# A change to a kernel

A Trainium2 kernel in Tile for eight cores. Each change is traced through the code before it is run; then its result is given, and at the end why.

## The inputs

From the reference program:

~~~python
kernel_name = 'mk_conv_seq_d1_conv_nchw512_r2_6f6ea7'
_drawn_inputs = setup_float32
def setup_float32(seed: int=0):
    np.random.seed(seed)
    _w = jnp.asarray
    def _rec_inputs():
        import jax
        import jax.numpy as jnp
        _gk = jax.random.key(0)
        x = 7.22e-05 + 1 * jax.random.normal(jax.random.fold_in(_gk, 1), (4, 256, 32, 32), jnp.float32)
        return x
    x = _rec_inputs()
    def _L0_conv_setup():
        import jax, jax.numpy as jnp
        import numpy as np
        N_HEADS = 4
        N_GROUPS = 32
        EPS = 1e-05
        def _group_norm(x, w, b):
            bsz, c, h, wd = x.shape
            xg = x.reshape(bsz, N_GROUPS, c // N_GROUPS, h, wd)
            mean = xg.mean(axis=(2, 3, 4), keepdims=True)
            var = xg.var(axis=(2, 3, 4), keepdims=True)
            xg = (xg - mean) * jax.lax.rsqrt(var + EPS)
            x = xg.reshape(bsz, c, h, wd)
            return x * w[None, :, None, None] + b[None, :, None, None]
        def _conv1x1(x, w, b):
            return jnp.einsum('bchw,oc->bohw', x, w) + b[None, :, None, None]
        key = jax.random.key(0)
        ks = jax.random.split(key, 6)
        c = 256
        x = jax.random.normal(ks[0], (4, c, 32, 32), dtype=jnp.float32)
        s = 1.0 / np.sqrt(c)
        wq = jax.random.normal(ks[1], (c, c), dtype=jnp.float32) * s
        wk = jax.random.normal(ks[2], (c, c), dtype=jnp.float32) * s
        wv = jax.random.normal(ks[3], (c, c), dtype=jnp.float32) * s
        wp = jax.random.normal(ks[4], (c, c), dtype=jnp.float32) * s
        zeros = jnp.zeros((c,), dtype=jnp.float32)
        return {'x': x, 'gn_w': jnp.ones((c,), dtype=jnp.float32), 'gn_b': zeros, 'wq': wq, 'bq': zeros, 'wk': wk, 'bk': zeros, 'wv': wv, 'bv': zeros, 'wp': wp, 'bp': zeros}
    _L0_conv_all = _L0_conv_setup()
    _L0_conv_in = {k: v for k, v in _L0_conv_all.items() if k in ('gn_w', 'gn_b', 'wq', 'bq', 'wk', 'bk', 'wv', 'bv', 'wp', 'bp')}
    del _L0_conv_all
    return {'x': x, 'L0_conv_gn_w': _L0_conv_in['gn_w'], 'L0_conv_gn_b': _L0_conv_in['gn_b'], 'L0_conv_wq': _L0_conv_in['wq'], 'L0_conv_bq': _L0_conv_in['bq'], 'L0_conv_wk': _L0_conv_in['wk'], 'L0_conv_bk': _L0_conv_in['bk'], 'L0_conv_wv': _L0_conv_in['wv'], 'L0_conv_bv': _L0_conv_in['bv'], 'L0_conv_wp': _L0_conv_in['wp'], 'L0_conv_bp': _L0_conv_in['bp']}
def setup_float32(seed=0):
    import zlib
    import numpy as np
    out = dict(_drawn_inputs(seed))
    spreads = {'L0_conv_gn_w': (1.0, 0.2),
     'L0_conv_gn_b': (0.0, 0.1),
     'L0_conv_bq': (0.0, 0.8),
     'L0_conv_bk': (0.0, 0.8),
     'L0_conv_bv': (0.0, 0.1),
     'L0_conv_bp': (0.0, 0.1)}
    factors = {}
    for name, (base, spread) in spreads.items():
        noise = np.random.default_rng([zlib.crc32(name.encode()), seed]).standard_normal(out[name].shape)
        drawn = base * np.exp(spread * noise) if base else spread * noise
        out[name] = jnp.asarray(drawn.astype(out[name].dtype))
    for name, factor in factors.items():
        out[name] = (out[name] * factor).astype(out[name].dtype)
    return out
def setup_inputs():
    return {k: jnp.asarray(v).astype(jnp.bfloat16) for k, v in setup_float32(0).items()}
~~~

## The kernel

This version passes the check below.

~~~python
import concourse.bass as bass
import concourse.mybir as mybir
from concourse.libnrt import PhysicalAddress, get_dma_mask_from_physical, logical_to_physical_core_id
BF = mybir.dt.bfloat16
F32 = mybir.dt.float32
AF = mybir.ActivationFunctionType
ALU = mybir.AluOpType
ET = mybir.EngineType
C = 256
T = 1024
NB = 4
ORDER = [("p", 0), ("p", 1), ("p", 2), ("o", 0), ("p", 3), ("o", 1), ("o", 2), ("o", 3)]
EPS = 1e-5
def input_shard_spec():
    return {
        "x": (("core_a", "core_b"), None, None, None),
        "L0_conv_wq": ("hbm", None),
        "L0_conv_wk": ("hbm", None),
        "L0_conv_wv": ("hbm", None),
        "L0_conv_bq": ("hbm",),
        "L0_conv_bk": ("hbm",),
        "L0_conv_bv": ("hbm",),
    }
def kernel(tc, ins, outs):
    nc = tc.nc
    x = ins["x"][:, :, :, :].rearrange("b (ct p) h w -> (b ct) p (h w)", p=128)
    out_v = outs[0][:, :, :, :].rearrange("b (ct p) h w -> p (b ct) (h w)", p=128)
    from contextlib import ExitStack
    with ExitStack() as st:
        cp = st.enter_context(tc.tile_pool(name="cp", bufs=1))
        ep = st.enter_context(tc.tile_pool(name="ep", bufs=6))
        pp = st.enter_context(tc.tile_pool(name="pp", bufs=4))
        sp = st.enter_context(tc.tile_pool(name="spsum", bufs=3, space=bass.MemoryType.PSUM))
        mp = st.enter_context(tc.tile_pool(name="mpsum", bufs=2, space=bass.MemoryType.PSUM))
        pieces = [(i, 0, 2) for i in range(NB - 1)] + [(NB - 1, 0, 1), (NB - 1, 1, 2)]
        recv = [cp.tile([128, 4, c1 - c0, 256], BF, name=f"recv{i}_{c0}") for i, c0, c1 in pieces]
        arecv = [cp.tile([128, 2, 128], BF, name=f"arecv{k}") for k in range(2)]
        cc = st.enter_context(
            tc.collective(replica_groups=[list(range(8))], shared_outs=[a[:] for a in arecv] + [r[:] for r in recv], sems=2 + len(pieces))
        )
        st.enter_context(tc.manual_schedule(engines={ET.PE, ET.Activation, ET.DVE}))
        mine = nc.tensor.partition_id() % 2
        theirs = 1 - mine
        xt = cp.tile([128, 2, T], BF, name="xt")
        vrow = cp.tile([6, 128], BF, name="vrow")
        vrow2 = cp.tile([3, 128], BF, name="vrow2")
        wn = {n: cp.tile([128, C], BF, name=n + "_n") for n in ("wq", "wk", "wv")}
        wpn = cp.tile([128, 2, C], BF, name="wp_n")
        def ld_x(eng, ct, hh):
            eng.dma_start(out=xt[:, ct, hh * 512 : hh * 512 + 512], in_=x[ct][:, hh * 512 : hh * 512 + 512])
        def ld_w(eng, n):
            eng.dma_start(out=wn[n][:], in_=ins["L0_conv_" + n][:, :])
        def ld_v(eng, n, r, k):
            eng.dma_start(out=vrow[r : r + k, :], in_=ins["L0_conv_" + n][:].rearrange("(k p) -> k p", p=128))
        def ld_v2(eng, n, r, k):
            eng.dma_start(out=vrow2[r : r + k, :], in_=ins["L0_conv_" + n][:].rearrange("(k p) -> k p", p=128))
        nc.scalar.preload_act_table(AF.Abs_reciprocal_sqrt)
        ld_x(nc.sync, 0, 0)
        ld_x(nc.scalar, 0, 1)
        ld_x(nc.sync, 1, 0)
        ld_x(nc.scalar, 1, 1)
        ld_w(nc.sync, "wk")
        ld_w(nc.sync, "wq")
        ld_w(nc.sync, "wv")
        ld_v(nc.sync, "bq", 4, 1)
        ld_v(nc.sync, "bk", 5, 1)
        nc.sync.dma_start(out=wpn[:], in_=ins["L0_conv_wp"][:, :].rearrange("(ot p) c -> p ot c", p=128))
        warm = cp.tile([128, 512], BF, name="warm")
        ident = cp.tile([128, 128], BF, name="ident")
        nc.vector.memset(ident[:], 1.0)
        gmat = cp.tile([128, 128], F32, name="gmat")
        nc.vector.memset(gmat[:], 0.125)
        nc.vector.memset(warm[:], 0.0)
        epsc = cp.tile([128, 1], F32, name="epsc")
        nc.vector.memset(epsc[:], EPS)
        nc.gpsimd.affine_select(out=ident[:], in_=ident[:], compare_op=ALU.is_equal, fill=0.0, base=0, pattern=[[-1, 128]], channel_multiplier=1)
        g3 = gmat[:].rearrange("p (g e) -> p g e", e=8)
        nc.gpsimd.affine_select(out=g3, in_=g3, compare_op=ALU.is_ge, fill=0.0, base=0, pattern=[[-8, 16], [0, 8]], channel_multiplier=1)
        nc.gpsimd.affine_select(out=g3, in_=g3, compare_op=ALU.is_ge, fill=0.0, base=7, pattern=[[8, 16], [0, 8]], channel_multiplier=-1)
        ld_v(nc.gpsimd, "gn_w", 0, 2)
        ld_v(nc.gpsimd, "gn_b", 2, 2)
        ld_v2(nc.gpsimd, "bv", 0, 1)
        ld_v2(nc.gpsimd, "bp", 1, 2)
        v_sb = cp.tile([128, 8, 2, 65], BF, name="v_sb")
        nc.gpsimd.memset(v_sb[:, :, :, 64:65], 1.0)
        wps = mp.tile([128, 512], F32, name="m")
        def spin(n, cols, off=0):
            for _ in range(n):
                nc.tensor.matmul(wps[:, 0:cols], lhsT=warm[:, 0:128], rhs=warm[:, 0:cols], start=True, stop=True)
        for off in (mine, theirs):
            nc.tensor.matmul(wps[:, 0:128], lhsT=warm[:, 0:128], rhs=warm[:, bass.ds(off * 128, 128)], start=True, stop=True)
        spin(5, 512)
        st6 = cp.tile([128, 3, 6], F32, name="st6")
        mv = cp.tile([128, 2], F32, name="mv")
        s2 = cp.tile([128, 2], F32, name="s2")
        sm = cp.tile([128, 2, 2], F32, name="sm")
        junk = cp.tile([128, 2, 512], BF, name="junk")
        nc.vector.bn_stats(out=st6[:, 0, :], in_=xt[:, 0, 0:512])
        nc.vector.bn_aggr(out=mv[:], in_=st6[:, 0, :])
        nc.scalar.activation(junk[:, 0, :], xt[:, 0, 512:1024], AF.Copy, scale=1.0 / 1024, accum_out=s2[:, 0:1])
        nc.scalar.activation(junk[:, 1, :], xt[:, 0, 512:1024], AF.Square, scale=1024.0**-0.5, accum_out=s2[:, 1:2])
        nc.vector.bn_stats(out=st6[:, 1, :], in_=xt[:, 1, 0:512])
        nc.vector.bn_stats(out=st6[:, 2, :], in_=xt[:, 1, 512:1024])
        half = cp.tile([128, 2], F32, name="half")
        nc.scalar.activation(half[:, 0:1], mv[:, 0:1], AF.Square, scale=0.5**0.5)
        nc.scalar.activation(half[:, 1:2], mv[:, 1:2], AF.Identity, scale=0.5, bias=half[:, 0:1])
        nc.scalar.activation(sm[:, 0, 0:1], mv[:, 0:1], AF.Identity, scale=0.5, bias=s2[:, 0:1])
        nc.scalar.activation(sm[:, 0, 1:2], half[:, 1:2], AF.Identity, bias=s2[:, 1:2])
        nc.vector.bn_aggr(out=sm[:, 1, :], in_=st6[:, 1:3, :].rearrange("p a b -> p (a b)"))
        nc.vector.scalar_tensor_tensor(out=sm[:, 1, 1:2], in0=sm[:, 1, 0:1], scalar=sm[:, 1, 0:1], in1=sm[:, 1, 1:2], op0=ALU.mult, op1=ALU.add)
        gps = mp.tile([128, 2, 2], F32, name="m")
        wT = sp.tile([128, 2, 3, 128], BF, name="s")
        for w, n in enumerate(("wk", "wq", "wv")):
            for ct in range(2):
                nc.tensor.transpose(wT[:, ct, w, :], wn[n][:, ct * 128 : ct * 128 + 128], ident[:])
        spin(1, 256)
        nc.tensor.matmul(gps[:].rearrange("p a b -> p (a b)"), lhsT=gmat[:], rhs=sm[:].rearrange("p a b -> p (a b)"), start=True, stop=True)
        vps = sp.tile([128, 6], BF, name="s")
        nc.tensor.transpose(vps[:], vrow[:], ident[0:6, 0:6])
        wr = cp.tile([128, 2, 3, 128], BF, name="wr")
        wt = cp.tile([128, 2, 3, 128], BF, name="wt")
        nvar = cp.tile([128, 2], F32, name="nvar")
        rstd = cp.tile([128, 2], F32, name="rstd")
        xn = [cp.tile([128, 2, 512], BF, name=f"xn{hh}") for hh in range(2)]
        vcol = cp.tile([128, 6], F32, name="vcol")
        vcol2 = cp.tile([128, 3], F32, name="vcol2")
        gbb = cp.tile([128, 2], BF, name="gbb")
        def centre(ct, hh):
            sl = slice(hh * 512, hh * 512 + 512)
            nc.vector.tensor_scalar(out=xn[hh][:, ct, :], in0=xt[:, ct, sl], scalar1=gps[:, ct, 0:1], scalar2=None, op0=ALU.subtract)
        for ct in range(2):
            nc.vector.tensor_scalar(out=nvar[:, ct : ct + 1], in0=gps[:, ct, 0:1], scalar1=gps[:, ct, 0:1], scalar2=gps[:, ct, 1:2], op0=ALU.mult, op1=ALU.subtract)
        nc.scalar.copy(wr[:], wT[:])
        nc.scalar.activation(rstd[:], nvar[:], AF.Abs_reciprocal_sqrt, scale=-1.0, bias=epsc[:])
        nc.scalar.copy(vcol[:], vps[:])
        nc.scalar.copy(gbb[:], vps[:, 2:4])
        nc.scalar.preload_act_table(AF.Exp)
        centre(0, 0)
        centre(1, 0)
        def scale_w(eng, ct, lo, hi):
            eng.tensor_scalar(out=wt[:, ct, lo:hi, :], in0=wr[:, ct, lo:hi, :], scalar1=rstd[:, ct : ct + 1], scalar2=vcol[:, ct : ct + 1], op0=ALU.mult, op1=ALU.mult)
        scale_w(nc.vector, 0, 0, 2)
        scale_w(nc.vector, 1, 0, 2)
        spin(20, 128)
        bps = mp.tile([128, 6], F32, name="m")
        for k, w in enumerate((1, 0, 2)):
            for ct in range(2):
                nc.tensor.matmul(bps[:, k : k + 1], lhsT=wr[:, ct, w, :], rhs=gbb[:, ct : ct + 1], start=(k == 0 and ct == 0), stop=(k == 2 and ct == 1), skip_group_check=True)
        bias = cp.tile([128, 3], F32, name="bias")
        nc.vector.tensor_tensor(out=bias[:, 0:2], in0=bps[:, 0:2], in1=vcol[:, 4:6], op=ALU.add)
        centre(0, 1)
        centre(1, 1)
        for ct in range(2):
            scale_w(nc.gpsimd, ct, 2, 3)
        k_sb = cp.tile([128, T], BF, name="k_sb")
        q_sb = cp.tile([128, 8, 128], BF, name="q_sb")
        def mm_k(ps, hh):
            for ct in range(2):
                nc.tensor.matmul(ps, lhsT=wt[:, ct, 0, :], rhs=xn[hh][:, ct, :], start=(ct == 0), stop=(ct == 1))
        def mm_q(ps, hh, which):
            for ct in range(2):
                xv = xn[hh][:, ct, :].rearrange("p (i r) -> p i r", r=256)
                nc.tensor.matmul(ps, lhsT=wt[:, ct, 1, :], rhs=xv[:, :, bass.ds(which * 128, 128)], start=(ct == 0), stop=(ct == 1))
        def ev_q(ps, b0, n):
            nc.vector.tensor_scalar(out=q_sb[:, b0 : b0 + n, :], in0=ps, scalar1=bias[:, 0:1], scalar2=None, op0=ALU.add)
        def mm_v(ps, hh, ts=range(4)):
            for t in ts:
                for ct in range(2):
                    nc.tensor.matmul(ps[:, t, :], lhsT=xn[hh][:, ct, t * 128 : t * 128 + 128], rhs=wt[:, ct, 2, :], start=(ct == 0), stop=(ct == 1))
        def ev_v(ps, t0):
            nc.vector.tensor_copy(v_sb[:, t0 : t0 + 4, :, 0:64], ps[:].rearrange("p t (h d) -> p t h d", d=64))
        s_t = {}
        e_t = {}
        av_t = {}
        def mm_s(n):
            b, g = n // 2, n % 2
            kind, i = ORDER[b]
            qb = i + NB * (kind == "o")
            s = s_t[n] = sp.tile([128, 2, 4, 128], F32, name="s")
            for t4 in range(4):
                t = 4 * g + t4
                for j in range(2):
                    nc.tensor.matmul(s[:, j, t4, :], lhsT=k_sb[64 * j : 64 * j + 64, t * 128 : t * 128 + 128], rhs=q_sb[64 * j : 64 * j + 64, qb, :], start=True, stop=True)
        def do_exp(n):
            e = e_t[n] = ep.tile([128, 2, 4, 128], BF, name="e")
            if n == 15:
                for lo, hi in ((0, 3), (3, 4)):
                    nc.scalar.activation(e[:, :, lo:hi], s_t[n][:, :, lo:hi], AF.Exp, scale=0.125)
            else:
                nc.scalar.activation(e[:], s_t[n][:], AF.Exp, scale=0.125)
        bank = {}
        def mm_av(n, k0=0, k1=4):
            b, g = n // 2, n % 2
            if b not in bank:
                bank[b] = mp.tile([128, 512], F32, name="m") if b < 7 else sp.tile([128, 512], F32, name="s")
            av = bank[b][:, 0:130].rearrange("p (j d) -> p j d", d=65)
            for t4 in range(k0, k1):
                for j in range(2):
                    nc.tensor.matmul(
                        av[:, j, :],
                        lhsT=e_t[n][:, j, t4, :],
                        rhs=v_sb[:, 4 * g + t4, j, :],
                        start=(g == 0 and t4 == 0 and j == 0),
                        stop=(g == 1 and t4 == 3 and j == 1),
                        skip_group_check=True,
                    )
        a_t = {}
        atp = cp.tile([128, NB, 128], BF, name="atp")
        ato = cp.tile([128, NB, 128], BF, name="ato")
        def norm(b):
            av = bank[b][:, 0:130].rearrange("p (j d) -> p j d", d=65)
            r = pp.tile([128, 2], F32, name="r")
            nc.vector.reciprocal(r[:], av[:, :, 64])
            a_t[b] = pp.tile([128, 2, 64], BF, name="a")
            nc.vector.tensor_tensor(out=a_t[b][:], in0=av[:, :, 0:64], in1=r[:].unsqueeze(2).to_broadcast([128, 2, 64]), op=ALU.mult)
        def transp(b):
            tps = bank[b][:, 128:256]
            nc.tensor.matmul(tps, lhsT=a_t[b][:].rearrange("p h d -> p (h d)"), rhs=ident[:], start=True, stop=True)
            kind, i = ORDER[b]
            dst = atp if kind == "p" else ato
            nc.vector.tensor_scalar(out=dst[:, i, :], in0=tps, scalar1=bias[:, 2:3], scalar2=None, op0=ALU.add)
        wpt = cp.tile([128, 2, 2, 128], BF, name="wpt")
        def wp_turn(b):
            ps = bank[b][:, 256:512].bitcast(BF).rearrange("p (a c) -> p a c", a=4)
            for k, off in enumerate((mine, theirs)):
                for ot in range(2):
                    nc.tensor.transpose(ps[:, 2 * k + ot, :], wpn[:, ot, bass.ds(off * 128, 128)], ident[:])
            return lambda: nc.vector.tensor_copy(wpt[:].rearrange("p a b c -> p (a b) c"), ps)
        def proj(i, b=None):
            if b is not None:
                ops = [bank[b][:, 256:384], bank[b][:, 384:512]]
            elif i == NB - 2:
                t = sp.tile([128, 512], F32, name="s")
                ops = [t[:, 0:128], t[:, 128:256]]
            else:
                ops = [mp.tile([128, 512], F32, name="m")[:, 0:128], sp.tile([128, 512], F32, name="s")[:, 0:128]]
            for k in range(b is not None, 3):
                for ot in range(2):
                    if k == 0:
                        xv = xt[:, ot, i * 256 : i * 256 + 256]
                        lhsT, rhs = ident[:], xv[:, bass.ds(mine * 128, 128)]
                        first = ot == 0 or i == NB - 1
                    elif k == 1:
                        lhsT, rhs = wpt[:, 1, ot, :], arecv[i // 2][:, i % 2, :]
                        first = False
                    else:
                        lhsT, rhs, first = wpt[:, 0, ot, :], ato[:, i, :], False
                    nc.tensor.matmul(ops[ot], lhsT=lhsT, rhs=rhs, start=first, stop=(k == 2), skip_group_check=True)
            if b is not None:
                return lambda: nc.vector.tensor_tensor(out=recv[i][:, 0, :, 0:128], in0=bank[b][:, 256:512].rearrange("p (o q) -> p o q", o=2), in1=xres[:, :, i, :], op=ALU.add)
            elif i == NB - 2:
                for ot in range(2):
                    nc.scalar.activation(recv[i][:, 0, ot, 0:128], ops[ot], AF.Identity, bias=vcol2[:, 1 + ot : 2 + ot])
            else:
                nc.scalar.activation(recv[i][:, 0, 0, 0:128], ops[0], AF.Identity, bias=vcol2[:, 1:2])
                nc.vector.tensor_scalar(out=recv[i + 1][:, 0, 0, 0:128], in0=ops[1], scalar1=vcol2[:, 2:3], scalar2=None, op0=ALU.add)
        pb = sp.tile([128, 2, 512], F32, name="s")
        pc = sp.tile([128, 2, 512], F32, name="s")
        q01 = sp.tile([128, 2, 128], F32, name="s")
        mm_k(pb[:, 0, :], 0)
        nc.scalar.activation(k_sb[:, 0:512], pb[:, 0, :], AF.Identity, bias=bias[:, 1:2])
        mm_q(q01[:], 0, theirs)
        ev_q(q01[:], 0, 2)
        nc.tensor.matmul(bps[:, 3:6], lhsT=vrow2[:], rhs=ident[0:3, 0:3], start=True, stop=True)
        nc.scalar.copy(vcol2[:], bps[:, 3:6])
        nc.scalar.activation(bias[:, 2:3], bps[:, 2:3], AF.Identity, bias=vcol2[:, 0:1])
        mm_k(pc[:, 0, :], 1)
        nc.vector.tensor_scalar(out=k_sb[:, 512:1024], in0=pc[:, 0, :], scalar1=bias[:, 1:2], scalar2=None, op0=ALU.add)
        q23 = mp.tile([128, 2, 128], F32, name="m")
        mm_q(q23[:], 1, theirs)
        ev_q(q23[:], 2, 2)
        mm_s(0)
        do_exp(0)
        va = mp.tile([128, 4, 128], F32, name="m")
        mm_v(va, 0, (0, 1))
        mm_s(1)
        do_exp(1)
        mm_v(va, 0, (2, 3))
        ev_v(va, 0)
        mm_s(2)
        vb = mp.tile([128, 4, 128], F32, name="m")
        mm_v(vb, 1)
        ev_v(vb, 4)
        mm_s(3)
        def own_q(hh, b):
            ps = bank[b][:, 256:512].rearrange("p (i q) -> p i q", i=2)
            mm_q(ps, hh, mine)
            return lambda: ev_q(ps, 4 + 2 * hh, 2)
        mine_p = nc.gpsimd.partition_id() % 2
        xres = cp.tile([128, 2, 2, 128], F32, name="xres")
        for ct in range(2):
            xv = xt[:, ct, 0:512].rearrange("p (i r) -> p i r", r=256)
            nc.gpsimd.tensor_scalar(out=xres[:, ct], in0=xv[:, :, bass.ds(mine_p * 128, 128)], scalar1=vcol2[:, 1 + ct : 2 + ct], scalar2=None, op0=ALU.add)
        def arms():
            for arm in tc.SwitchCoreId([ET.Pool, ET.SP], n=128):
                me, rank = int(arm) % 128, arm.logical % 8
                yield me, rank, [logical_to_physical_core_id(arm.logical - rank + r) for r in range(8)]
        def send(dst, src, sem, me, phys):
            a = PhysicalAddress.from_phys(phys)
            cc.remote_dma(dst, src, remote_sem=sem, pid=a.pnc, routing_id=a.rid, dma_engine_mask=get_dma_mask_from_physical(me, phys))
        def engines(src, dst):
            return bin(get_dma_mask_from_physical(src, dst)).count("1")
        def trade(k, me, rank, phys):
            other = phys[rank ^ 1]
            send(arecv[k][:], atp[:, 2 * k : 2 * k + 2, :], cc.sems[k], me, other)
            cc.wait_inc(cc.sems[k], engines(other, me), acquire=[arecv[k][:]])
        def gather(ks, me, rank, phys):
            for k in ks:
                i, c0, c1 = pieces[k]
                if rank:
                    for c in range(c1 - c0):
                        lo = 128 * (rank % 2)
                        send(recv[k][:, rank // 2, c, lo : lo + 128], recv[k][:, 0, c, 0:128], cc.sems[2 + k], me, phys[0])
                else:
                    cc.wait_inc(cc.sems[2 + k], (c1 - c0) * sum(engines(p, me) for p in phys[1:]), acquire=[recv[k][:]])
                    ov = out_v[:, :, i * 256 : i * 256 + 256].rearrange("p (b c) t -> p b c t", c=2)
                    nc.sync.dma_start(out=ov[:, :, c0:c1, :], in_=recv[k][:])
        for b in range(5):
            for n in (2 * b + 3, 2 * b + 4):
                if n > 3:
                    mm_s(n)
            for n in (2 * b + 2, 2 * b + 3):
                do_exp(n)
            if b:
                transp(b - 1)
            if b == 2:
                for arm in arms():
                    trade(0, *arm)
            mm_av(2 * b)
            mm_av(2 * b + 1)
            spare = {0: lambda: own_q(0, b), 1: lambda: own_q(1, b), 2: lambda: wp_turn(b), 4: lambda: proj(0, b)}.get(b)
            drain = spare() if spare else None
            norm(b)
            if drain:
                drain()
        mm_s(13)
        do_exp(12)
        do_exp(13)
        mm_av(10)
        transp(4)
        for arm in arms():
            gather([0], *arm)
            trade(1, *arm)
        mm_av(11)
        norm(5)
        mm_s(14)
        do_exp(14)
        mm_av(12)
        transp(5)
        mm_s(15)
        do_exp(15)
        drain = proj(1, 6)
        mm_av(13)
        norm(6)
        drain()
        mm_av(14)
        transp(6)
        mm_av(15, 0, 3)
        proj(2)
        mm_av(15, 3, 4)
        norm(7)
        transp(7)
        proj(3)
        for arm in arms():
            gather(range(1, len(pieces)), *arm)
~~~

## The check

Each version is built for the chip and then run in the instruction-level simulator with its race detector on. The run must end, and the outputs must be finite and agree with the reference within bounds. A version can fail by a data race, a semaphore race, a deadlock, NaN or inf, wrong values, a read of memory that it has not written, or a refusal by the build. The simulator fills memory that was never written with NaN and refuses most reads of bytes that still belong to an earlier tile. Tile gives a tile its slot at its first write; tiles of one tag take their slots in the order in which the code first writes them, while other ready work may be reordered; a deadlock over slots is found when the kernel is built.

## Change 1, to the kernel above

~~~diff
--- before.py
+++ after.py
@@ -11,6 +11,7 @@
 NB = 4
 ORDER = [("p", 0), ("p", 1), ("p", 2), ("o", 0), ("p", 3), ("o", 1), ("o", 2), ("o", 3)]
 EPS = 1e-5
+LIMIT_BITS = 0x44000000
 def input_shard_spec():
     return {
         "x": (("core_a", "core_b"), None, None, None),
@@ -218,7 +219,10 @@
             nc.tensor.matmul(tps, lhsT=a_t[b][:].rearrange("p h d -> p (h d)"), rhs=ident[:], start=True, stop=True)
             kind, i = ORDER[b]
             dst = atp if kind == "p" else ato
-            nc.vector.tensor_scalar(out=dst[:, i, :], in0=tps, scalar1=bias[:, 2:3], scalar2=None, op0=ALU.add)
+            if b < 3:
+                nc.vector.tensor_scalar(out=dst[:, i, :], in0=tps, scalar1=bias[:, 2:3], scalar2=None, op0=ALU.add)
+            else:
+                nc.vector.scalar_tensor_tensor(out=dst[:, i, :], in0=tps, scalar=bias[:, 2:3], in1=corr[:, i + NB * (kind == "o"), :], op0=ALU.add, op1=ALU.add)
         wpt = cp.tile([128, 2, 2, 128], BF, name="wpt")
         def wp_turn(b):
             ps = bank[b][:, 256:512].bitcast(BF).rearrange("p (a c) -> p a c", a=4)
@@ -280,17 +284,80 @@
         mm_s(2)
         vb = mp.tile([128, 4, 128], F32, name="m")
         mm_v(vb, 1)
+        def own_q(hh, b):
+            bank[b] = mp.tile([128, 512], F32, name="m")
+            ps = bank[b][:, 256:512].rearrange("p (i q) -> p i q", i=2)
+            mm_q(ps, hh, mine)
+            ev_q(ps, 4 + 2 * hh, 2)
+        own_q(0, 0)
         ev_v(vb, 4)
         mm_s(3)
-        def own_q(hh, b):
-            ps = bank[b][:, 256:512].rearrange("p (i q) -> p i q", i=2)
-            mm_q(ps, hh, mine)
-            return lambda: ev_q(ps, 4 + 2 * hh, 2)
+        own_q(1, 1)
+        ones = cp.tile([128, 1], BF, name="ones")
+        nc.gpsimd.memset(ones[:], 1.0)
+        big = cp.tile([128, 2, 512], BF, name="big")
+        bsq = cp.tile([128, 2, 512], BF, name="bsq")
+        flag = cp.tile([1, 1], F32, name="flag")
+        bmax = cp.tile([128, 1], BF, name="bmax")
+        corr = cp.tile([128, 8, 128], F32, name="corr")
+        nc.gpsimd.memset(corr[:], 0.0)
+        def lengths(eng, k, t):
+            eng.tensor_tensor(out=big[:, k], in0=t[:, 0:512], in1=t[:, 512:1024], op=ALU.abs_max)
+            eng.tensor_tensor(out=bsq[:, k], in0=big[:, k], in1=big[:, k], op=ALU.mult)
+        def longest(b):
+            lps = bank[b][:, 480:496].rearrange("p (c j) -> p c j", j=2)
+            for c in range(8):
+                for j in range(2):
+                    nc.tensor.matmul(lps[:, c, j : j + 1], lhsT=bsq[64 * j : 64 * j + 64, c // 4, (c % 4) * 128 : (c % 4) * 128 + 128], rhs=ones[64 * j : 64 * j + 64, :], start=True, stop=True, skip_group_check=True)
+            nc.vector.tensor_reduce(out=bmax[:], in_=bank[b][:, 480:496], axis=mybir.AxisListType.X, op=ALU.max)
+        def longest2(b):
+            row = bank[b][0:1, 384:448].bitcast(BF)
+            nc.tensor.transpose(row, bmax[:], ident[:])
+            nc.vector.tensor_reduce(out=flag[:], in_=row, axis=mybir.AxisListType.X, op=ALU.max)
+        def exact(done, live, pending):
+            ss = sp.tile([128, 2, 512], F32, name="s")
+            pT = mp.tile([128, 8, 128], BF, name="m")
+            avs = mp.tile([128, 512], F32, name="m")
+            av = avs[:, 0:130].rearrange("p (j d) -> p j d", d=65)
+            p_sb = cp.tile([128, T], BF, name="p_sb")
+            pT_sb = cp.tile([128, 8, 128], BF, name="pT_sb")
+            top = cp.tile([128, 1], F32, name="top")
+            r = cp.tile([128, 2], F32, name="r_x")
+            a = cp.tile([128, 2, 64], BF, name="a_x")
+            for qb in range(8):
+                for j in range(2):
+                    rows = slice(64 * j, 64 * j + 64)
+                    for hh in range(2):
+                        nc.tensor.matmul(ss[:, hh, :], lhsT=q_sb[rows, qb, :], rhs=k_sb[rows, hh * 512 : hh * 512 + 512], start=True, stop=True)
+                    nc.vector.tensor_reduce(out=top[:], in_=ss[:], axis=mybir.AxisListType.XY, op=ALU.max)
+                    nc.vector.tensor_scalar(out=top[:], in0=top[:], scalar1=-0.125, scalar2=None, op0=ALU.mult)
+                    nc.scalar.activation(p_sb[:].rearrange("p (a b) -> p a b", a=2), ss[:], AF.Exp, scale=0.125, bias=top[:])
+                    for t in range(8):
+                        nc.tensor.transpose(pT[:, t, :], p_sb[:, t * 128 : t * 128 + 128], ident[:])
+                    nc.vector.tensor_copy(pT_sb[:], pT[:])
+                    for t in range(8):
+                        nc.tensor.matmul(av[:, j, :], lhsT=pT_sb[:, t, :], rhs=v_sb[:, t, j, :], start=(t == 0 and j == 0), stop=(t == 7 and j == 1), skip_group_check=True)
+                nc.vector.reciprocal(r[:], av[:, :, 64])
+                nc.vector.tensor_tensor(out=a[:], in0=av[:, :, 0:64], in1=r[:].unsqueeze(2).to_broadcast([128, 2, 64]), op=ALU.mult)
+                nc.tensor.matmul(avs[:, 128:256], lhsT=a[:].rearrange("p h d -> p (h d)"), rhs=ident[:], start=True, stop=True)
+                nc.vector.tensor_copy(corr[:, qb, :], avs[:, 128:256])
+            for b in range(done):
+                kind, i = ORDER[b]
+                dst = atp if kind == "p" else ato
+                nc.vector.tensor_scalar(out=dst[:, i, :], in0=corr[:, i + NB * (kind == "o"), :], scalar1=bias[:, 2:3], scalar2=None, op0=ALU.add)
+            for n in live:
+                nc.vector.memset(e_t[n][:], 1.0)
+            for n in pending:
+                nc.vector.memset(s_t[n][:], 0.0)
+            nc.vector.memset(q_sb[:], 0.0)
+            nc.vector.memset(v_sb[:, :, :, 0:64], 0.0)
         mine_p = nc.gpsimd.partition_id() % 2
         xres = cp.tile([128, 2, 2, 128], F32, name="xres")
         for ct in range(2):
             xv = xt[:, ct, 0:512].rearrange("p (i r) -> p i r", r=256)
             nc.gpsimd.tensor_scalar(out=xres[:, ct], in0=xv[:, :, bass.ds(mine_p * 128, 128)], scalar1=vcol2[:, 1 + ct : 2 + ct], scalar2=None, op0=ALU.add)
+        lengths(nc.gpsimd, 0, k_sb)
+        lengths(nc.gpsimd, 1, q_sb[:].rearrange("p a b -> p (a b)"))
         def arms():
             for arm in tc.SwitchCoreId([ET.Pool, ET.SP], n=128):
                 me, rank = int(arm) % 128, arm.logical % 8
@@ -319,16 +386,22 @@
             for n in (2 * b + 3, 2 * b + 4):
                 if n > 3:
                     mm_s(n)
-            for n in (2 * b + 2, 2 * b + 3):
-                do_exp(n)
+            do_exp(2 * b + 2)
             if b:
                 transp(b - 1)
-            if b == 2:
+            if b == 3:
+                limit = nc.values_load(flag[:].bitcast(mybir.dt.int32), min_val=-(2**31), max_val=2**31 - 1)
+                with tc.If(limit > LIMIT_BITS, preferred_fallthrough_block=False):
+                    exact(3, (6, 7, 8), (9, 10))
                 for arm in arms():
                     trade(0, *arm)
+            do_exp(2 * b + 3)
             mm_av(2 * b)
             mm_av(2 * b + 1)
-            spare = {0: lambda: own_q(0, b), 1: lambda: own_q(1, b), 2: lambda: wp_turn(b), 4: lambda: proj(0, b)}.get(b)
+            if b == 2:
+                longest(b)
+                longest2(b)
+            spare = {2: lambda: wp_turn(b), 4: lambda: proj(0, b)}.get(b)
             drain = spare() if spare else None
             norm(b)
             if drain:
~~~

### Trace

**1. Hunks in order.**
- `LIMIT_BITS = 0x44000000`: an integer constant, the fp32 pattern of 512.0.
- `transp`: blocks b ≥ 3 now add `corr[:, i + NB * (kind == "o"), :]` as well as the bias.
- `own_q` moves ahead of the loop. It allocates `bank[0]` and `bank[1]` (tag "m") itself and evicts at once.
- - New SBUF tiles outside `exact`: `ones`, `big`, `bsq`, `flag`, `bmax`, `corr`. New helpers: `lengths` (Pool), `longest` and `longest2` (PE and DVE, in `bank[2]`), `exact` (tags "s" and "m").
- Loop: the exps are split around `transp`; `trade(0)` moves from b == 2 to b == 3 behind a `tc.If`; b == 2 runs `longest` and `longest2`; `spare` loses entries 0 and 1.

**2. Does the early allocation of banks 0 and 1 deadlock tag "m" (2 slots)?** First writes run wps, gps, bps, q23, va, vb, bank0, bank1.
- bank0 needs va's slot. `ev_v(va, 0)` is already issued on DVE, so the slot comes free.
- bank1 needs vb's slot. `ev_v(vb, 4)` stands after `own_q(0, 0)` and before `own_q(1, 1)`. PE reaches `mm_s(3)` and then waits only for DVE work placed earlier.
- `mm_av(0)` finds `0 in bank` and reuses it.
- bank2 is first written at `mm_av(4)`, after `transp(0)` at b = 1. bank3 is written at `mm_av(6)`, after `transp(1)` at b = 2.

No cycle appears.

**3. Are own queries ready and in the right slots?** `ev_q(ps, 4 + 2 * hh, 2)` fills q_sb blocks 4..5 and 6..7, while the theirs queries filled 0..3. `lengths(nc.gpsimd, 1, ...)` reads all 1024 columns after them in code. The finished q group occupies columns 256:512 of bank 0. The later `start` of `mm_av(0)` clears written bits, not data, and `ev_q` is ordered by Tile. All bytes have writers.

**4. Split exps and "s" slots (3).**
- b = 0: `mm_s` adds none (3 and 4 filter to 4). s4 needs s1's slot; exp(1) was issued before. exp(2) and exp(3) follow.
- b = 2: `mm_s(7)` and `mm_s(8)` need the slots of s4 and s5, both exp'd at b = 1.
- b = 3: `mm_s(9)` and `mm_s(10)` take the slots of s6 and s7; exp(8) comes next.
- b = 4: `mm_s(11)` and `mm_s(12)` follow, with exp(9) done after the If in b = 3 and exp(10) after `mm_s(12)`. s11 takes s8's slot and s12 takes s9's.

At the If, s8 is spent and s9, s10 are live, so `ss` has one free slot. `pending` = (9, 10) matches.

**5. Slots and state at the If.** `transp(2)` precedes it, so banks 1 and 2 are both finished, and pT and avs take the two "m" slots. bank3 is written only at `mm_av(6)`, after it. `live` = (6, 7, 8): exp 6, 7 and 8 are issued, av 6 and later are not. After the branch e is 1, v is 0 and the ones column stays, so the denominators are 1024 and the numerators 0. Blocks 3..7 then yield bias + corr, and blocks 0..2 are rewritten into atp by the `done` loop. ORDER[0..2] are p0, p1, p2, so `trade(0)`, sending p0 and p1 after the If, sends the right bytes. With the branch not taken, corr is the memset 0. Values agree on both paths.

**6. Does the threshold make sense?** `big` bounds each pair of columns by absolute maximum, and its squares summed over 64 rows bound squared lengths. If both lengths squared are at most 512, scores times 0.125 are at most 64, and e^64 is finite. Positive fp32 compares correctly as int32. With biases of spread 0.8 the sums should sit near 150 to 300, so the branch is likely skipped. If `abs_max` has the usual meaning, no overflow follows. The Trainium skill does not say whether Pool accepts that op; this remains a small build risk.

**7. `longest(2)` operands and its bank.** `lps = bank[b][:, 480:496]` is 64 bytes of one bank. The loop runs c = 0..7, j = 0, 1:
- c=0, j=0: `lhsT=bsq[0:64, 0, 0:128]`, `rhs=ones[0:64]`, output column 480. This is a row tile starting at partition 0.
- c=0, j=1: `lhsT=bsq[64:128, 0, 0:128]`, `rhs=ones[64:128]`, output column 481. This row tile starts at partition 64.
- c=4, j=0: column 488, from `bsq[0:64, 1, 0:128]`.
- c=7, j=1: column 495, row tile 64.

All sixteen write 128 partitions of the same bank, alternating row tiles back to back, with one fp32 column each. Is anything between neighbours? No instruction and no wait: all sixteen sit on PE with no data dependence between them.

The Trainium skill's PSUM page states that different row tiles may not access one bank at the same time and that software must synchronise them; it reports silently wrong sums at 1 to 2 columns. Its TensorE page says matmuls in different row groups run concurrently, starting about 4 ns apart, so queue order does not separate them. Tile gives two TensorE instructions queue order only.

By contrast `mm_s` writes `s[:, j, t4, :]`, where j picks a separate 2 KiB bank (4·128·4 bytes). The alternation there never shares a bank; here it does. This is an unordered bank conflict, and it runs on every execution, whichever way the If goes.

**8. Does `exact` share that problem?** Its j = 0 and j = 1 score matmuls write the same `ss` banks. Between them stand the DVE reduce and the ACT exp reading `ss`, and the next write waits for those. Within one j, `hh` picks different banks. No conflict there.

**9. `longest2` and `wp_turn`.** `row` is [1, 128] bf16 in columns 384:448, the input `bmax` is [128, 1] bf16, and the identity is [128, 128]: legal, with 2-byte elements and an even count. `wp_turn` overwrites 256:512 afterwards, behind the DVE reads of 480:496 and of `row`. av in 0:130 is untouched as data. `flag` is written before `values_load` at b = 3. `max` into bf16 adds nothing up, so low-precision accumulation is not involved.

**10. Remaining operands.** `scalar_tensor_tensor` takes one PSUM input (`tps`) and one SBUF input (`corr`): legal on VectorE. The `corr` memset on Pool is ordered by Tile. SBUF growth is about 15 KiB, mostly corr, p_sb and pT_sb.

**11. Weighing.** Slots, branch state and values hold. The met fault is step 7: PE writes from row tiles 0 and 64 into one PSUM bank with nothing between them, unconditional at b = 2. The `abs_max` question on Pool is only possible. The forecast is a PSUM bank conflict, with the residual chance that the checker treats PE writes as ordered by their queue.

Verdict before the run: it fails with a data race (chance of passing: 36 in 100).

### Result

The version was refused by the build.

~~~text
AssertionError: tensor_tensor on nc.gpsimd: abs_max with in0 dt.bfloat16, in1 dt.bfloat16 and out dt.bfloat16 has no Pool-engine datapath: with a floating-point out the Pool engine runs only pow, or add, subtract and mult on floating-point inputs (neuron-cc: NCC_IBIR766 "the Pool engine only supports pow/add/subtract/mult for float TensorTensor", or NCC_IXCG966 / NCC_IXCG083 when in0 is a 32- or 64-bit integer); use nc.vector.tensor_tensor
~~~

## Trying a fix

The message names abs_max on nc.gpsimd with bfloat16 inputs and output, for which Pool has no datapath. That is the line `eng.tensor_tensor(out=big[:, k], in0=t[:, 0:512], in1=t[:, 512:1024], op=ALU.abs_max)`, added by the change in `lengths`; both calls pass `nc.gpsimd`. Step 6 left this open. The maximum has to run on VectorE, as the message proposes, while the square is a mult and may stay on Pool. Behind it stands step 7's fault: in `longest` sixteen matmuls alternate between row tiles 0 and 64 in one bank of `bank[2]`. Queue order does not separate them. One 128-row matmul per `c`, with a two-column 0/1 matrix, gives the same two sums and has no second row tile. Its memsets go on VectorE.

~~~diff
--- before.py
+++ after.py
@@ -294,6 +294,8 @@
         mm_s(3)
         own_q(1, 1)
-        ones = cp.tile([128, 1], BF, name="ones")
-        nc.gpsimd.memset(ones[:], 1.0)
+        ones = cp.tile([128, 2], BF, name="ones")
+        nc.vector.memset(ones[:], 0.0)
+        nc.vector.memset(ones[0:64, 0:1], 1.0)
+        nc.vector.memset(ones[64:128, 1:2], 1.0)
         big = cp.tile([128, 2, 512], BF, name="big")
         bsq = cp.tile([128, 2, 512], BF, name="bsq")
@@ -303,11 +305,10 @@
         nc.gpsimd.memset(corr[:], 0.0)
         def lengths(eng, k, t):
-            eng.tensor_tensor(out=big[:, k], in0=t[:, 0:512], in1=t[:, 512:1024], op=ALU.abs_max)
+            nc.vector.tensor_tensor(out=big[:, k], in0=t[:, 0:512], in1=t[:, 512:1024], op=ALU.abs_max)
             eng.tensor_tensor(out=bsq[:, k], in0=big[:, k], in1=big[:, k], op=ALU.mult)
         def longest(b):
             lps = bank[b][:, 480:496].rearrange("p (c j) -> p c j", j=2)
             for c in range(8):
-                for j in range(2):
-                    nc.tensor.matmul(lps[:, c, j : j + 1], lhsT=bsq[64 * j : 64 * j + 64, c // 4, (c % 4) * 128 : (c % 4) * 128 + 128], rhs=ones[64 * j : 64 * j + 64, :], start=True, stop=True, skip_group_check=True)
+                nc.tensor.matmul(lps[:, c, :], lhsT=bsq[:, c // 4, (c % 4) * 128 : (c % 4) * 128 + 128], rhs=ones[:], start=True, stop=True, skip_group_check=True)
             nc.vector.tensor_reduce(out=bmax[:], in_=bank[b][:, 480:496], axis=mybir.AxisListType.X, op=ALU.max)
         def longest2(b):
~~~

VectorE takes the two maxima after the queries and keys are written, and Pool keeps only mult. The eight matmuls write the same 16 columns, so `bmax` and the limit keep their meaning. The two extra columns of `ones` and three small memsets add no slot. VectorE waits for nothing of Pool there, so no cycle is expected. The residual risk is a further refusal behind this one, most likely at `values_load` or the `tc.If` with tiles first written inside it. Chance of passing: 72 in 100.

The patched version stopped with an error in the simulator.

~~~text
concourse.bass_interp.WorkerFailure: Worker process crashed during simulation: 1 (exit code 1), 2 (exit code 1), 3 (exit code 1), 4 (exit code 1), 5 (exit code 1), 6 (exit code 1), 7 (exit code 1), 8 (exit code 1)
Worker 1 raised NotImplementedError: DVE TensorTensor out=[dt.bfloat16@big_345_set:[[1024, 128], [1, 512]]] in=[dt.bfloat16@k_sb_249_set:[[1024, 128], [1, 512]], dt.bfloat16@k_sb_249_set+512:[[1024, 128], [1, 512]]] op=AluOpType.abs_max  update:S[DVE_88]+=3 layer=timed_kernel: abs_max has no VectorE implementation on trn2 (neuron-cc rejects it); use GpSimd
(The other workers' errors are in this exception's `raised`, and on stderr.)
~~~

### A second try, on top of the first

The run shows that the first try named the fault rightly but fell short: the build now accepts the kernel, yet the simulator stops at the moved line. The message names DVE TensorTensor with out `big` and the two 512-column halves of `k_sb`, op abs_max, which has no VectorE implementation on trn2. Its advice to use GpSimd is closed for this bf16 output by the first message. The op itself in `lengths` is therefore the slip, for `k_sb` and `q_sb` alike. The repair must supply max(|a|,|b|) squared without it. Rounding a square keeps order, so the larger of the two rounded squares equals the square of the larger magnitude. Pool can mult all 1024 columns into `big`, widened to 1024 per operand, and VectorE can take max of its halves into `bsq`. `longest` then reads the same values.

~~~diff
--- before.py
+++ after.py
@@ -298,5 +298,5 @@
         nc.vector.memset(ones[0:64, 0:1], 1.0)
         nc.vector.memset(ones[64:128, 1:2], 1.0)
-        big = cp.tile([128, 2, 512], BF, name="big")
+        big = cp.tile([128, 2, 1024], BF, name="big")
         bsq = cp.tile([128, 2, 512], BF, name="bsq")
         flag = cp.tile([1, 1], F32, name="flag")
@@ -305,6 +305,6 @@
         nc.gpsimd.memset(corr[:], 0.0)
         def lengths(eng, k, t):
-            nc.vector.tensor_tensor(out=big[:, k], in0=t[:, 0:512], in1=t[:, 512:1024], op=ALU.abs_max)
-            eng.tensor_tensor(out=bsq[:, k], in0=big[:, k], in1=big[:, k], op=ALU.mult)
+            eng.tensor_tensor(out=big[:, k, :], in0=t[:, 0:1024], in1=t[:, 0:1024], op=ALU.mult)
+            nc.vector.tensor_tensor(out=bsq[:, k, :], in0=big[:, k, 0:512], in1=big[:, k, 512:1024], op=ALU.max)
         def longest(b):
             lps = bank[b][:, 480:496].rearrange("p (c j) -> p c j", j=2)
~~~

Only mult on Pool and max on VectorE remain, and no abs_max is left. `big` grows by 2 KiB per partition, within SBUF. VectorE now waits for Pool before the loop, but Pool waits there only for keys, queries and `vcol2`, all written earlier, so no cycle arises. The build has already accepted the `tc.If` and its slots. What weighs against it is what the simulator has yet to reach: the bf16 row transpose, the flag's load and the trade after the branch. Chance of passing: 77 in 100.

The patched version passed the check.

The pass confirms that squaring on Pool and taking the maximum on VectorE cures the refused op; the patched version was not run on a chip. No run tested the `longest` hunk alone, so the row-tile conflict stays unproven by the check. VectorE gives up its independence of Pool there. Two slips: "two extra columns of `ones`" is one, and beside "keys, queries and `vcol2`" Pool also reads `xt`.

## Why change 1 failed

The deciding rule comes from the two messages together: `abs_max` on bf16 tensors has no `tensor_tensor` form on Pool, and none on VectorE on trn2 either, so another engine cannot cure it and the op has to go. Before the change no `tensor_tensor` ran on Pool: its arithmetic was `tensor_scalar` with mult in `scale_w` and with add for `xres`, and no line used `abs_max`.

On a chip. The build refuses this version, so no program exists and nothing reaches a chip.

The trace in hindsight. Step 6 went wrong. It reached `abs_max` on Pool, assumed that the skill leaves the matter open, and called it "a small build risk"; step 10 checked other operands and never returned to it. A build refusal precedes any race, so step 11 should have weighed the doubt about the op ahead of the forecast race.

Step 7's conflict between row tiles 0 and 64 rests on the PSUM page, but no run shows it: the refusal came first, and the second run already carried the new matmuls. The patched version lacks it, because `rhs=ones[:]` and `bsq[:, ...]` span all 128 rows in one matmul per `c`.

Two smaller slips. Step 4 says that at b = 0 `mm_s` "adds none", yet `n > 3` lets `mm_s(4)` through. Step 10's 15 KiB is about 12 KiB: 4096 bytes for `corr` and 2048 each for `big`, `bsq`, `p_sb` and `pT_sb`, plus small tiles.

To carry over. When a change puts a floating-point `tensor_tensor` on `nc.gpsimd`, check its op against pow, add, subtract and mult before tracing races, since a build refusal comes first; and before moving the op to VectorE, check that VectorE has it too.
